# A change to a kernel

A Trainium2 kernel in raw Bass. Each change is traced through the code before it is run; then its result is given, and at the end why.

## The inputs

From the reference program:

~~~python
kernel_name = 'mk_gnn_resnorm_d1_gnn_r64_a62aba'
_drawn_inputs = setup_inputs
def setup_inputs(seed: int=0):
    np.random.seed(seed)
    _w = jnp.asarray
    def _rec_inputs():
        import jax
        import jax.numpy as jnp
        _gk = jax.random.key(seed)
        x = -0.0003713 + 1 * jax.random.normal(jax.random.fold_in(_gk, 1), (100000, 128), jnp.float32)
        src = jax.random.randint(jax.random.fold_in(_gk, 2), (50000,), 0, 100000, jnp.int32)
        dst = jnp.minimum((100000 * jax.random.uniform(jax.random.fold_in(_gk, 3), (50000,)) ** 2.0).astype(jnp.int32), 99999)
        _o = jnp.argsort(dst, stable=True)
        src = src[_o]
        dst = dst[_o]
        edge_attr_64 = 0.000155561 + 1.00019 * jax.random.normal(jax.random.fold_in(_gk, 11), (50000, 64), jnp.float32)
        return (x, src, dst, edge_attr_64)
    x, src, dst, edge_attr_64 = _rec_inputs()
    def _L0_gnn_setup():
        import jax, jax.numpy as jnp
        import numpy as np
        N, E, D, ED = (100000, 9375, 128, 64)
        RMS_EPS = 1.1920929e-07
        DEG_POWER = 0.5
        key = jax.random.key(seed)
        ks = jax.random.split(key, 12)
        s = 0.05
        return {'x': jax.random.normal(ks[0], (N, D), jnp.float32), 'edge_index': jax.random.randint(ks[1], (2, E), 0, N, jnp.int32), 'edge_attr': jax.random.normal(ks[2], (E, ED), jnp.float32), 'W1n': jax.random.normal(ks[3], (D, D), jnp.float32) * s, 'b1n': jnp.zeros((D,), jnp.float32), 'W2n': jax.random.normal(ks[4], (D, D), jnp.float32) * s, 'b2n': jnp.zeros((D,), jnp.float32), 'W1e': jax.random.normal(ks[5], (ED, D), jnp.float32) * s, 'b1e': jnp.zeros((D,), jnp.float32), 'W2e': jax.random.normal(ks[6], (D, D), jnp.float32) * s, 'b2e': jnp.zeros((D,), jnp.float32), 'gin_eps': jnp.float32(0.0), 'rms_w': jnp.ones((D,), jnp.float32)}
    _L0_gnn_all = _L0_gnn_setup()
    _L0_gnn_in = {k: v for k, v in _L0_gnn_all.items() if k in ('W1n', 'b1n', 'W2n', 'b2n', 'W1e', 'b1e', 'W2e', 'b2e', 'gin_eps', 'rms_w')}
    del _L0_gnn_all
    return {'x': x, 'src': src, 'dst': dst, 'edge_attr_64': edge_attr_64, 'L0_gnn_W1n': _L0_gnn_in['W1n'], 'L0_gnn_b1n': _L0_gnn_in['b1n'], 'L0_gnn_W2n': _L0_gnn_in['W2n'], 'L0_gnn_b2n': _L0_gnn_in['b2n'], 'L0_gnn_W1e': _L0_gnn_in['W1e'], 'L0_gnn_b1e': _L0_gnn_in['b1e'], 'L0_gnn_W2e': _L0_gnn_in['W2e'], 'L0_gnn_b2e': _L0_gnn_in['b2e'], 'L0_gnn_gin_eps': _L0_gnn_in['gin_eps'], 'L0_gnn_rms_w': _L0_gnn_in['rms_w']}
def setup_inputs(seed=0):
    import zlib
    import numpy as np
    out = dict(_drawn_inputs(seed))
    spreads = {'L0_gnn_b1n': (0.0, 0.413),
     'L0_gnn_b2n': (0.0, 0.1),
     'L0_gnn_b1e': (0.0, 2.0),
     'L0_gnn_b2e': (0.0, 2.0),
     'L0_gnn_rms_w': (1.0, 0.2)}
    factors = {'edge_attr_64': 6.833, 'L0_gnn_W1e': 6.826, 'L0_gnn_W2e': 5.415}
    for name, (base, spread) in spreads.items():
        noise = np.random.default_rng([zlib.crc32(name.encode()), seed]).standard_normal(out[name].shape)
        drawn = base * np.exp(spread * noise) if base else spread * noise
        out[name] = jnp.asarray(drawn.astype(out[name].dtype))
    for name, factor in factors.items():
        out[name] = (out[name] * factor).astype(out[name].dtype)
    return out
~~~

## The kernel

This version passes the check below. Parts that the changes do not touch are left out, as marked.

~~~python
import concourse.bass as bass
from concourse import mybir
from contextlib import ExitStack
class Count:
    def __init__(self, i, per, base, first=1):
        self.i, self.per, self.base, self.first = i, per, base, first
    def __add__(self, k):
        return Count(self.i, self.per, self.base + k, self.first)
    def __sub__(self, k):
        return Count(self.i, self.per, self.base - k, self.first)
    def __mul__(self, k):
        return Count(self.i, self.per * k, self.base * k, self.first)
    def __floordiv__(self, k):
        assert self.per % k == 0
        return Count(self.i, self.per // k, self.base // k, self.first)
    def value(self):
        return self.i * self.per + self.base if self.base >= 0 else self.i * self.per - -self.base
def build(nc, x, src, dst, edge_attr, W1n, b1n, W2n, b2n, W1e, b1e, W2e, b2e, gin_eps, rms_w, out):
    f32 = mybir.dt.float32
    bf16 = mybir.dt.bfloat16
    f16 = mybir.dt.float16
    i32 = mybir.dt.int32
    ALU = mybir.AluOpType
    ACT = mybir.ActivationFunctionType
    P = 128
    N, D = x.shape
    E, ED = edge_attr.shape
    RMS_EPS = 1.1920929e-07
    EPS_FLOOR = 1e-12
    LN_EPS = 1e-05
    TB = 4
    W = TB * P
    T = -(-E // P)
    BATCHES = -(-T // TB)
    BATCHES += BATCHES % 2
    CW = BATCHES * TB
    LAST_P = E - (P - 1) * T
    FIN_B, FIN_J = (T - 1) // TB, (T - 1) % TB
    assert 0 < LAST_P < T and FIN_B == BATCHES - 1 and FIN_J < TB - 1
    NO_NODE = 2 * N
    XS = 40
    SR = 4
    EB = 4
    DR = 4
    TEMPS = 8
    DRAIN = 7
    XN_FREE = 20
    ROWS = (P - 1) // 16 * 16
    SKIP = 1000000.0
    BIG = 65536.0
    HIGH = -(-N // P)
    HIGH += HIGH % 2
    HCH = -(-HIGH // P)
    DIGIT = 2048
    assert E < 65504 and (N + P) * 2 < 2 ** 24
    NPP = N // P
    NREM = N - NPP * P
    BN = 16
    SPB = BN // TB
    BLOCKS = -(-(NPP + 1) // BN)
    LASTC = NPP - (BLOCKS - 1) * BN
    assert 0 < LASTC < BN
    STEPS = SPB * BLOCKS
    XR, AR = 4, 4
    RR, ZR = 4, 16
    OUT_LAG = 6
    OR = 4
    SPLIT = BLOCKS - 4
    agg_d = nc.dram_tensor("agg_scratch", (N + P, D), f32)
    agg_rows = agg_d[:, :]
    high_d = nc.dram_tensor("src_high_scratch", (CW * P,), f16)
    with ExitStack() as ctx:
        def sb(name, shape, dt=f32):
            return ctx.enter_context(nc.sbuf_tensor(name, shape, dt))
        def sem(name):
            return ctx.enter_context(nc.semaphore(name))
        def sems(name, n):
            return [sem(f"{name}{i}") for i in range(n)]
        ident = sb("ident", [P, P])
        iota_i = sb("iota_i", [P, HIGH], i32)
        iota_h = sb("iota_h", [P, HIGH], f16)
# ... lines 82 to 101 left out
        def sb(name, shape, dt=f32):
            return early.enter_context(nc.sbuf_tensor(name, shape, dt))
        xs = sb("xs", [P, XS, TB, D])
        src_x = sb("src_x", [P, CW], i32)
# ... lines 106 to 109 left out
        src_lo = sb("src_lo", [P, CW])
        cont = sb("cont", [P, T])
        dd = sb("dd", [P, T])
        src_hi = sb("src_hi", [P, CW])
        high_b = sb("high_b", [BATCHES, W], f16)
        zeros = sb("zeros", [P, BN, D])
        digits = sb("digits", [P, HCH, 2, P], f16)
        ea = sb("ea", [P, 2, EB * TB, ED])
        highq = sb("highq", [P, 2, EB * W], f16)
        picks = sb("picks", [P, 2, HCH, W], f16)
        deg = sb("deg", [P, DR, TB])
        ds = sb("ds", [P, 2, TB])
# ... lines 122 to 141 left out
        def sb(name, shape, dt=f32):
            return counting.enter_context(nc.sbuf_tensor(name, shape, dt))
        hi_i = sb("hi_i", [P, T], i32)
        lo_i = sb("lo_i", [P, T], i32)
        src_hi_i = sb("src_hi_i", [P, CW], i32)
        src_lo_i = sb("src_lo_i", [P, CW], i32)
        oh_hi = sb("oh_hi", [P, 2, TB, HIGH], f16)
        steps = sb("steps", [P, 2, TB, P], f16)
        counting.close()
        summing = early.enter_context(ExitStack())
        def sb(name, shape, dt=f32):
            return summing.enter_context(nc.sbuf_tensor(name, shape, dt))
        cnt = sb("cnt", [P, HCH * P])
        sums_t = sb("sums_t", [P, HCH, P])
        cnt2 = sb("cnt2", [P, HCH, P])
        cnt_i = sb("cnt_i", [P, HCH * P], i32)
        digit_i = sb("digit_i", [P, 2, HCH * P], i32)
        summing.close()
        def sb(name, shape, dt=f32):
            return early.enter_context(nc.sbuf_tensor(name, shape, dt))
        picked = sb("picked", [P, TB, 2, P])
        eaT = sb("eaT", [ED, 2, W])
        he = sb("he", [P, 2, W])
        msg = sb("msg", [P, 2, TB, D])
        sums = sb("sums", [P, 2, TB, D])
        scaled = sb("scaled", [P, SR, TB, D])
        early.close()
        def sb(name, shape, dt=f32):
            return persistent.enter_context(nc.sbuf_tensor(name, shape, dt))
        res = sb("res", [P, RR, TB, D])
        on = sb("on", [P, OR, BN, D])
# ... lines 173 to 192 left out
        ps = [ctx.enter_context(nc.psum_tensor(f"bank{i}", [P, 512], f32)) for i in range(8)]
# ... lines 194 to 209 left out
        src_parts = sem("src_parts")
# ... lines 211 to 230 left out
        first_counted = sem("first_counted")
        second_counted = sem("second_counted")
# ... lines 233 to 253 left out
        out_sent = sems("out_sent", OR)
# ... lines 255 to 274 left out
        fin_ready = sem("fin_ready")
        fin_last = sem("fin_last")
        offset_ready = sem("offset_ready")
        fin_dve = sem("fin_dve")
# ... lines 279 to 282 left out
        def at(n):
            return n.value() if isinstance(n, Count) else n
        def need(eng, s, value):
            if isinstance(value, Count):
                assert value.per * value.first + value.base > 0
            if not (isinstance(value, int) and value <= 0):
                eng.wait_ge(s, at(value))
        def apart(eng, passed):
            eng.sem_inc(passed, 1)
        def run(eng, total, unroll, step, tail=0, head=1, peel=0, begin=0):
            rounds = total // unroll - peel
            for n in range(begin, head * unroll):
                step(n, n % unroll)
            with eng.Fori(head, rounds) as i:
                for u in range(unroll):
                    step(Count(i, unroll, u, head), u)
            for n in range(rounds * unroll, total + tail):
                step(n, n % unroll)
        def live(n, total):
            return not isinstance(n, int) or 0 <= n < total
        def late(B):
            return isinstance(B, int) and B >= BLOCKS - 2
        def block_loads(B, ring):
            return (B // ring + 1 + (isinstance(B, int) and B == BLOCKS - 1)) * 16
        def ag_landed(B, slot):
            return block_loads(B, AR) - 16 * (slot == 0)
        def place(n, u):
            return n // SPB, (u // SPB) % XR, (u // SPB) % AR, (u % SPB) * TB
        ZERO_FIRST, ZERO_THEN = 8, 20
        ZERO_AHEAD = len(agg_zeroed)
        ZERO_DMAS = BLOCKS + 2
        EA_TAIL = BATCHES - LAST_P // (EB * TB) * EB
        WEIGHTS = 8
        def ea_rows(b):
            return max(0, min(EB * TB, LAST_P - b * EB * TB))
        def ea_dmas(b):
            return 1 if ea_rows(b) == EB * TB else 3 if ea_rows(b) else 2
        def ea_loaded(b):
            if isinstance(b, Count):
                return (b // (2 * EB) + 1) * 16
            return 16 * sum(ea_dmas(k) for k in range(b // EB % 2, b // EB + 1, 2))
        def plain(b):
            return min(TB, T - 1 - b * TB)
        x_main = x[0:NPP * P, :].rearrange("(p i) d -> p i d", p=P)
        ag_main = agg_d[0:NPP * P, :].rearrange("(p i) d -> p i d", p=P)
        out_main = out[0:NPP * P, :].rearrange("(p i) d -> p i d", p=P)
        @block.sync
        def _(sp):
            sp.dma_start(src_x[:, 0:LAST_P], bass.AP(src.tensor, 0, [[T, P], [1, LAST_P]])).then_inc(src_in, 16)
            sp.wait_ge(src_padded, 1)
            sp.dma_start(src_x[0:ROWS, LAST_P:T], bass.AP(src.tensor, LAST_P, [[T, ROWS], [1, T - LAST_P]])
                         ).then_inc(src_in, 16)
            sp.dma_start(src_x[ROWS:P - 1, LAST_P:T],
                         bass.AP(src.tensor, ROWS * T + LAST_P, [[T, P - 1 - ROWS], [1, T - LAST_P]])).then_inc(src_in, 16)
            sp.wait_ge(zero_set, 1)
            def zero(first, last):
                for k in range(first, min(last, BLOCKS)):
                    c, w = k * BN, min(BN, NPP - k * BN)
                    need(sp, agg_zeroed[k % ZERO_AHEAD], 16 * (k // ZERO_AHEAD))
                    sp.dma_start(ag_main[:, c:c + w, :], zeros[:, 0:w, :]).then_inc(agg_zeroed[k % ZERO_AHEAD], 16)
# ... lines 343 to 358 left out
            def row_loads(b):
                n = min(EB, BATCHES - b * EB) * W
                need(sp, picks_ready, (b - 1) * EB)
                sp.dma_start(highq[:, b % 2, 0:n],
                             high_d[b * EB * W:b * EB * W + n].rearrange("(o c) -> o c", o=1).partition_broadcast(P)
                             ).then_inc(highq_in[b % 2], 16)
            def edge_loads(b):
                s, first, w, v = b % 2, b * EB * TB, min(EB * TB, T - b * EB * TB), ea_rows(b)
                def rows(lo, hi, n):
                    sp.dma_start(ea[lo:hi, s, 0:n, :].rearrange("p t d -> p (t d)"),
                                 bass.AP(edge_attr.tensor, (lo * T + first) * ED, [[T * ED, hi - lo], [1, n * ED]])
                                 ).then_inc(ea_in[s], 16)
# ... lines 371 to 382 left out
            zero(ZERO_THEN, BLOCKS)
            sp.dma_start(agg_d[NPP * P:N, :], zeros[0:NREM, 0, :]).then_inc(agg_zeroed[BLOCKS % ZERO_AHEAD], 16)
            sp.dma_start(agg_d[N:N + P, :], zeros[:, 0, :]).then_inc(agg_zeroed[(BLOCKS + 1) % ZERO_AHEAD], 16)
            for b in range(2, -(-BATCHES // EB)):
                edge_loads(b)
                row_loads(b)
            def load_block(tile, slot, whole, view, B, landed):
                if isinstance(B, int) and B == BLOCKS - 1:
                    sp.dma_start(tile[:, slot, 0:LASTC, :], view[:, B * BN:NPP, :]).then_inc(landed, 16)
                    sp.dma_start(tile[0:NREM, slot, LASTC, :], whole[NPP * P:N, :]).then_inc(landed, 16)
                else:
                    sp.dma_start(tile[:, slot, :, :], view[:, bass.ds(at(B * BN), BN), :]).then_inc(landed, 16)
            sp.wait_ge(msg_ready, BATCHES - XN_FREE)
            for B in range(XR):
# ... lines 397 to 400 left out
            def node_block(B, u):
                if live(B, BLOCKS):
                    if not isinstance(B, int) or B > 0:
                        need(sp, cT_done, (B - AR + 1) * SPB)
                        load_block(ag, u % AR, agg_d, ag_main, B, ag_in[u % AR])
                    if not isinstance(B, int) or B >= XR:
                        sp.wait_ge(xsc_ready, at((B - XR + 1) * SPB))
                        load_block(xn, u % XR, x, x_main, B, xn_in[u % XR])
                C, o = B - OUT_LAG, (u - OUT_LAG) % OR
                if live(C, BLOCKS):
                    if isinstance(C, int) and C == BLOCKS - 1:
                        for k in range(SPB):
                            c, w = k * TB, min(TB, LASTC - k * TB)
                            sp.wait_ge(fin_ready, C * SPB + min(k + 1, SPB - 1))
                            sp.wait_ge(fin_dve, k + 1)
                            sp.wait_ge(fin_last, C * SPB + min(k + 1, SPB - 1))
                            sp.dma_start(out_main[:, C * BN + c:C * BN + c + w, :], on[:, o, c:c + w, :]
                                         ).then_inc(out_sent[o], 16)
                        sp.dma_start(out[NPP * P:N, :], on[0:NREM, o, LASTC, :]).then_inc(out_sent[o], 16)
                    else:
                        need(sp, fin_ready, (C + 1) * SPB)
                        need(sp, fin_last, (C + 1) * SPB)
                        sp.dma_start(out_main[:, bass.ds(at(C * BN), BN), :], on[:, o, :, :]).then_inc(out_sent[o], 16)
            run(sp, BLOCKS, XR, node_block, tail=OUT_LAG, head=2)
            for o in range(OR):
                blocks = len(range(o, BLOCKS, OR))
                sp.wait_ge(out_sent[o], 16 * (blocks + SPB * int((BLOCKS - 1) % OR == o)))
        @block.gpsimd
        def _(pool):
            pool.memset(src_x[:, LAST_P:CW], 0).then_inc(src_padded, 1)
            pool.memset(ident[:, :], 0.0).then_inc(consts, 1)
            pool.memset(low_m[:, :], 1.0).then_inc(consts, 1)
            pool.memset(up_m[:, :], 1.0).then_inc(consts, 1)
            pool.iota(iota_i[:, :], pattern=[[1, HIGH]], base=0, channel_multiplier=0).then_inc(consts, 1)
            pool.wait_ge(consts, 3)
            pool.affine_select(out=ident[:, :], in_=ident[:, :], compare_op=ALU.not_equal, fill=1.0, base=0,
                               pattern=[[-1, P]], channel_multiplier=1).then_inc(ident_s, 1)
            pool.iota(high_i[:, :], pattern=[[P, HCH]], base=0, channel_multiplier=1).then_inc(consts, 1)
            pool.iota(gidx_i[:, :], pattern=[[1, T]], base=1, channel_multiplier=T).then_inc(consts, 1)
            pool.iota(fin_no_i[:, :], pattern=[[1, 1]], base=N, channel_multiplier=1).then_inc(consts, 1)
# ... lines 441 to 445 left out
            def gather(t):
                b, j = t // TB, t % TB
                if b == XS - TEMPS and j == 0:
                    pool.wait_ge(lists_ready, 1)
                if b >= XS and j == 0:
                    pool.wait_ge(msg_ready, b - XS + 1)
                pool.indirect_dma_start(out=xs[:, b % XS, j, :], out_offset=None, in_=x,
                                        in_offset=bass.IndirectOffsetOnAxis(ap=src_x[:, t:t + 1], axis=0)
                                        ).then_inc(xs_in[b % XS], 16)
            def scatter(t):
                b, j = t // TB, t % TB
                pool.wait_ge(scaled_ready, t + 1)
                pool.indirect_dma_start(out=agg_rows,
                                        out_offset=bass.IndirectOffsetOnAxis(ap=sca_i[:, t:t + 1], axis=0),
                                        in_=scaled[:, b % SR, j, :], in_offset=None,
                                        bounds_check=N - 1, oob_is_err=False).then_inc(scattered[b % SR], 16)
# ... lines 462 to 479 left out
            def node_step(n, u):
                m, s = n - 6, (u - 6) % 4
                if live(m, STEPS):
# ... lines 483 to 489 left out
                    last.then_inc(xsc_ready, 1)
                m, v = n - 18, (u - 18) % ZR
                if live(m, STEPS):
                    B, o, h = m // SPB, ((u - 18) // SPB) % OR, ((u - 18) % SPB) * TB
                    tiles = range(TB - 1 if not isinstance(B, int) or B < SPLIT else 2)
                    if isinstance(B, int) and B == BLOCKS - 1:
                        tiles = range(2, 2 + int(m < STEPS - 1))
                    if h == 0:
                        pool.wait_ge(mean_ready, at(B + 1))
                        pool.wait_ge(rstd_ready, at(B + 1))
                        need(pool, out_sent[o], B // OR * 16)
                        apart(pool, pool_passed)
                    for j in tiles:
# ... lines 503 to 505 left out
                    if tiles:
                        last.then_inc(fin_ready, 1)
            run(pool, STEPS, SPB * XR, node_step, tail=18, head=3)
        @block.scalar
        def _(act):
# ... lines 511 to 517 left out
            act.wait_ge(consts, 4)
            act.activation(iota_h[:, :], iota_i[:, :], ACT.Copy).then_inc(iota_set, 1)
            act.wait_ge(src_parts, 1)
            act.activation(src_hi[:, :], src_hi_i[:, :], ACT.Copy).then_inc(src_cols, 1)
            act.activation(src_lo[:, :], src_lo_i[:, :], ACT.Copy).then_inc(src_cols, 1)
            act.wait_ge(high_turned, 1)
            act.activation(high_b[:, :], ps[2][0:BATCHES, :], ACT.Copy).then_inc(high_ready, 1)
            act.wait_ge(dst_cols, 1)
            act.wait_ge(iota_set, 1)
            def count_step(b, u):
                s = u % 2
                need(act, counted, b - 1)
                for j in range(TB):
                    act.activation(steps[:, s, j, :], iota_h[:, 0:P], ACT.Sign,
                                   bias=dst_step[:, bass.ds(at(b * TB + j), 1)]).then_inc(steps_ready, 1)
            run(act, BATCHES, 2, count_step)
            act.wait_ge(dst_in, 48)
            act.wait_ge(before_in, 32)
            act.activation(dst_f[:, :], dst_x[:, :], ACT.Copy).then_inc(dst_set, 1)
            act.wait_ge(lengths_ready, 2)
            act.activation(dd[:, :], length[:, :], ACT.Sqrt).then_inc(dd_ready, 1)
            act.activation(fin_dd[:, :], fin_len[:, :], ACT.Sqrt).then_inc(dd_ready, 1)
            def take_inputs(b, u):
                act.wait_ge(eaT_done, at(b + 1))
                need(act, h_done, b - 1)
                act.activation(eaT[:, u % 2, :], ps[2][0:ED, :], ACT.Copy).then_inc(eaT_ready, 1)
            def edge_step(b, u):
                if live(b, BATCHES):
# ... lines 546 to 549 left out
                if live(m, BATCHES):
                    act.wait_ge(msg_ready, at(m + 1))
                    act.wait_ge(ds_ready, at(m + 1))
                    need(act, summed, (m - 1) * TB)
                    for j in range(TB):
                        last = act.activation(ps[6 + r][:, j * P:(j + 1) * P], msg[:, r, j, :], ACT.Copy,
                                              scale=ds[:, r, j:j + 1])
                    last.then_inc(weighed, 1)
                if live(b + 1, BATCHES):
# ... lines 559 to 578 left out
            def root_variance(k, c):
                act.wait_ge(variance_ready, at(k + 1))
                need(act, rstd_ready, k - 1)
                act.activation(spread[:, c % 2, :], variance[:, c % 2, :], ACT.Sqrt, bias=ln_eps[:, 0:1],
                               scale=1.0 / D).then_inc(spread_ready, 1)
            def node_step(n, u):
# ... lines 585 to 591 left out
                if live(m, STEPS):
                    act.wait_ge(cT_done, at(m + 1))
                    need(act, hn_done, m - 1)
                    act.activation(cT[:, s, :], ps[s][:, :], ACT.Copy).then_inc(cT_ready, 1)
                m, s = n - 3, (u - 3) % 2
                if live(m, STEPS):
# ... lines 598 to 607 left out
                if live(m, STEPS):
# ... lines 609 to 614 left out
                    last.then_inc(ssq_ready, 1)
                m, v = n - 20, (u - 20) % ZR
                if live(m, STEPS):
                    B, o, h = m // SPB, ((u - 20) // SPB) % OR, ((u - 20) % SPB) * TB
                    share = 1 if not isinstance(B, int) or B < SPLIT else 2 if B < BLOCKS - 1 else int(m < STEPS - 1)
                    act.wait_ge(offset_ready, at(B + 1))
                    if h == 0:
                        need(act, out_sent[o], B // OR * 16)
                    for j in range(TB - share, TB):
                        last = act.activation(on[:, o, h + j, :], z[:, v, j, :], ACT.Identity,
                                              bias=offset[:, v // SPB, h + j:h + j + 1],
                                              scale=rstd[:, v // SPB, h + j:h + j + 1])
                    if share:
                        last.then_inc(fin_last, 1)
            run(act, STEPS, SPB * XR, node_step, tail=20, head=3)
        @block.vector
        def _(dve):
            done = [0]
            def link(ins):
                done[0] += 1
                ins.then_inc(dchain, 1)
                dve.wait_ge(dchain, done[0])
# ... lines 637 to 643 left out
            dve.wait_ge(dst_in, 48)
            dve.tensor_scalar(hi_i[:, :], dst_x[:, 1:T + 1], 7, None, ALU.arith_shift_right)
            link(dve.tensor_scalar(lo_i[:, :], dst_x[:, 1:T + 1], P - 1, None, ALU.bitwise_and))
            dve.tensor_copy(dst_hi[:, 0:T], hi_i[:, :])
            dve.tensor_scalar(dst_step[:, 0:T], lo_i[:, :], -1.0, 0.5, ALU.mult, ALU.add).then_inc(dst_cols, 1)
            dve.wait_ge(src_in, 48)
            dve.tensor_scalar(src_hi_i[:, :], src_x[:, :], 7, None, ALU.arith_shift_right)
            dve.tensor_scalar(src_lo_i[:, :], src_x[:, :], P - 1, None, ALU.bitwise_and).then_inc(src_parts, 1)
            dve.wait_ge(iota_set, 1)
            dve.wait_ge(dst_cols, 1)
            def count_step(b, u):
                s = u % 2
                need(dve, counted, b - 1)
                for j in range(TB):
                    dve.tensor_scalar(oh_hi[:, s, j, :], iota_h[:, :], dst_hi[:, bass.ds(at(b * TB + j), 1)], None,
                                      ALU.is_equal).then_inc(high_hot, 1)
# ... lines 660 to 670 left out
            for k in range(1, 3):
                link(dve.scalar_tensor_tensor(bias_p[:, 0, :, :], bias_p[:, k, :, :], ident[0:3, k:k + 1],
                                              bias_p[:, 0, :, :], ALU.mult, ALU.add))
            dve.tensor_copy(bias[0:3, :, :, :], bias_p[:, 0, :, :].unsqueeze(2).to_broadcast([3, 2, TB, D])
                            ).then_inc(bias_ready, 1)
            dve.wait_ge(counted, BATCHES)
            dve.memset(cnt[:, HIGH:HCH * P], 0.0)
            dve.tensor_copy(cnt[:, 0:512], ps[0][:, :])
            dve.tensor_copy(cnt[:, 512:HIGH], ps[1][:, 0:HIGH - 512]).then_inc(cnt_ready, 1)
            def pick_column(b, c):
                return dve.tensor_scalar(picks[:, b % 2, c, :], highq[:, b // EB % 2, b % EB * W:(b % EB + 1) * W], high_no[:, c:c + 1], None, ALU.is_equal)
            def pick_columns(b):
                dve.wait_ge(highq_in[0], 16)
                for c in range(HCH):
                    last = pick_column(b, c)
                last.then_inc(picks_ready, 1)
            pick_columns(0)
            dve.wait_ge(cnt_turned, 1)
            sums_flat = sums_t[:, :, :].rearrange("p c l -> p (c l)")
            dve.tensor_copy(sums_flat[:, 0:512], ps[4][:, :])
            link(dve.tensor_copy(sums_flat[:, 512:HCH * P], ps[5][:, 0:HCH * P - 512]))
            dve.tensor_tensor(cnt2[:, :, 0], sums_t[:, :, 0], sums_t[:, :, P - 1], ALU.add)
            link(dve.tensor_tensor(cnt2[:, :, 1:P], sums_t[:, :, 1:P], sums_t[:, :, 0:P - 1], ALU.subtract))
            link(dve.tensor_scalar(cnt_i[:, :], cnt2[:, :, :].rearrange("p c l -> p (c l)"), 0.5, None, ALU.mult))
            dve.tensor_scalar(digit_i[:, 0, :], cnt_i[:, :], DIGIT - 1, None, ALU.bitwise_and)
            link(dve.tensor_scalar(digit_i[:, 1, :], cnt_i[:, :], 65536 - DIGIT, None, ALU.bitwise_and))
            for d in range(2):
                last = dve.tensor_copy(digits[:, :, d, :], digit_i[:, d, :].rearrange("p (c l) -> p c l", l=P))
            last.then_inc(digits_ready, 1)
            dve.wait_ge(dst_set, 1)
            link(dve.tensor_copy(gidx[:, :], gidx_i[:, :]))
# ... lines 702 to 711 left out
            dve.tensor_copy(rows_b[:, 1, :], start[:, T - 1:T].to_broadcast([P, P]))
            dve.tensor_copy(rows_b[:, 2, :], edge3[:, 0:1].to_broadcast([P, P])).then_inc(ends_ready, 1)
            dve.memset(cont[:, 0:1], 0.0)
            dve.memset(sums[:, 1, TB - 1, :], 0.0)
# ... lines 716 to 746 left out
            dve.tensor_scalar(dd[:, :], dd[:, :], eps_inv[:, 0:1], None, ALU.mult)
            dve.tensor_scalar(fin_dd[:, :], fin_dd[:, :], eps_inv[:, 0:1], None, ALU.mult).then_inc(dd_scaled, 1)
            dve.wait_ge(src_cols, 2)
            def degree(b, j):
                if j == 0:
                    dve.wait_ge(first_counted, b + 1)
                    need(dve, ds_ready, b - DR + 1)
                if j == TB // 2:
                    dve.wait_ge(second_counted, b + 1)
                bank, c = ps[j // (TB // 2)], j % (TB // 2) * 2 * P
                return dve.scalar_tensor_tensor(picked[:, j, :, :], iota_h[:, 0:P].unsqueeze(1).to_broadcast([P, 2, P]),
                                                src_lo[:, b * TB + j:b * TB + j + 1],
                                                bank[:, c:c + 2 * P].rearrange("p (d l) -> p d l", l=P),
                                                ALU.is_equal, ALU.mult, accum_out=deg[:, b % DR, j:j + 1])
            def floor_degrees(b):
                dve.wait_ge(deg_picked, b + 1)
                dve.tensor_scalar(deg[:, b % DR, :], deg[:, b % DR, :], 1.0, None, ALU.max).then_inc(deg_floored, 1)
            def invert_degrees(b):
                dve.wait_ge(deg_floored, b + 1)
                dve.reciprocal(deg[:, b % DR, :], deg[:, b % DR, :]).then_inc(deg_ready, 1)
            def sum_tile(b, j):
                s, t = b % 2, b * TB + j
                if j == 0:
                    dve.wait_ge(weighed, b + 1)
                    need(dve, scaled_ready, (b - 1) * TB)
                need(dve, summed, t)
                dve.scalar_tensor_tensor(sums[:, s, j, :], sums[:, (s - (j == 0)) % 2, (j - 1) % TB, :],
                                         cont[:, t:t + 1], ps[6 + s][:, j * P:(j + 1) * P],
                                         ALU.mult, ALU.add).then_inc(summed, 1)
            def messages(b):
                s = b % 2
                short = 16 * (TB - 1 - FIN_J) if b == FIN_B else 0
                dve.wait_ge(xs_in[b % XS], (b // XS + 1) * 16 * TB - short)
                dve.wait_ge(m_done, b + 1)
                need(dve, weighed, b - 1)
                dve.tensor_tensor(msg[:, s, :, :].rearrange("p j d -> p (j d)"), ps[4 + s][:, :],
                                  xs[:, b % XS, :, :].rearrange("p j d -> p (j d)"), ALU.add).then_inc(msg_ready, 1)
            for b in range(BATCHES + 4):
                picking, found, mixed, adding = b + 1 < BATCHES, 0 <= b - 1 < BATCHES, 0 <= b - 2 < BATCHES, b >= 4
                if picking:
                    dve.wait_ge(highq_in[(b + 1) // EB % 2], ((b + 1) // (2 * EB) + 1) * 16)
                    need(dve, second_counted, b)
                for c in range(HCH):
                    if picking:
                        column = pick_column(b + 1, c)
                        if c == HCH - 1:
                            column.then_inc(picks_ready, 1)
                    if found:
# ... lines 795 to 802 left out
                    if b < BATCHES:
                        if c == 4:
                            degree(b, 0)
                        if c == 5:
                            degree(b, 1).then_inc(first_picked, 1)
                    if adding and 2 <= c < 2 + TB and (b - 4) * TB + c - 2 < T:
                        sum_tile(b - 4, c - 2)
                    if mixed and c == HCH - 1:
                        messages(b - 2)
            dve.tensor_copy(ps[6][:, :].rearrange("p (j d) -> p j d", d=D),
                            rms_b[:, :].unsqueeze(1).to_broadcast([P, TB, D])).then_inc(w_set, 1)
            dve.wait_ge(w_set, 1)
            def invert_spread(k, c):
                dve.wait_ge(spread_ready, at(k + 1))
                need(dve, fin_last, (k - 3) * SPB)
                dve.reciprocal(rstd[:, c, :], spread[:, c % 2, :]).then_inc(rstd_ready, 1)
            def set_offset(k, c):
                dve.wait_ge(rstd_ready, at(k + 1))
                dve.tensor_tensor(offset[:, c, :], neg_mean[:, c, :], rstd[:, c, :], ALU.mult
                                  ).then_inc(offset_ready, 1)
            def node_step(n, u):
# ... lines 824 to 871 left out
                k, c = (n - 17) // SPB, ((u - 17) // SPB) % 4
                if u % SPB == 1 and live(k, BLOCKS) and not late(k):
                    invert_spread(k, c)
                k, c = (n - 18) // SPB, ((u - 18) // SPB) % 4
                if u % SPB == 2 and live(k, BLOCKS) and not late(k):
                    set_offset(k, c)
                if n == STEPS + 11:
                    for k in range(BLOCKS - 2, BLOCKS):
                        invert_spread(k, k % 4)
                        set_offset(k, k % 4)
                m, v = n - 7, (u - 7) % ZR
                if live(m, STEPS):
                    dve.wait_ge(xsc_ready, at(m + 1))
                    dve.wait_ge(q_ready, at(m + 1))
                    need(dve, fin_ready, m - ZR + 1)
                    need(dve, fin_last, m - ZR + 1)
                    dve.tensor_tensor(z[:, v, :, :].rearrange("p j d -> p (j d)"), ps[7][:, :],
                                      xsc[:, v % 2, :, :].rearrange("p j d -> p (j d)"), ALU.add).then_inc(z_ready, 1)
                m, v = n - 18, (u - 18) % ZR
                if isinstance(m, int) and (BLOCKS - 1) * SPB <= m < STEPS:
                    B, o, h = m // SPB, ((u - 18) // SPB) % OR, ((u - 18) % SPB) * TB
                    dve.wait_ge(rstd_ready, B + 1)
                    need(dve, out_sent[o], B // OR * 16)
                    for j in range(2):
                        last = dve.tensor_scalar(on[:, o, h + j, :], z[:, v, j, :],
                                                 neg_mean[:, v // SPB, h + j:h + j + 1],
                                                 rstd[:, v // SPB, h + j:h + j + 1], ALU.add, ALU.mult)
                    last.then_inc(fin_dve, 1)
            run(dve, STEPS, SPB * XR, node_step, tail=18, head=2)
        @block.tensor
        def _(pe):
            pe.wait_ge(ident_s, 1)
# ... lines 904 to 908 left out
            def count_step(b, u):
                s = u % 2
                for j in range(TB):
                    pe.wait_ge(high_hot, at(b * TB + j + 1))
                    pe.wait_ge(steps_ready, at(b * TB + j + 1))
                    first = isinstance(b, int) and b == 0 and j == 0
                    end = isinstance(b, int) and b == BATCHES - 1 and j == TB - 1
                    pe.matmul(ps[0][:, :], steps[:, s, j, :], oh_hi[:, s, j, 0:512], start=first, stop=end)
                    last = pe.matmul(ps[1][:, 0:HIGH - 512], steps[:, s, j, :], oh_hi[:, s, j, 512:HIGH],
                                     start=first, stop=end)
                last.then_inc(counted, 1)
            run(pe, BATCHES, 2, count_step, peel=1)
            pe.wait_ge(cnt_ready, 1)
            for c in range(HCH):
                last = pe.transpose(ps[4 + c // 4][:, (c % 4) * P:(c % 4 + 1) * P], cnt[:, c * P:(c + 1) * P],
                                    ident[:, :])
            last.then_inc(cnt_turned, 1)
            pe.wait_ge(wts_in, 16 * WEIGHTS)
            pe.wait_ge(digits_ready, 1)
            def pick_counts(b, s, half):
                pe.wait_ge(picks_ready, at(b + 1))
                need(pe, deg_picked if half else first_picked, b)
                for j in range(TB // 2):
                    e = (half * TB // 2 + j) * P
                    for c in range(HCH):
                        last = pe.matmul(ps[half][:, j * 2 * P:(j + 1) * 2 * P], picks[:, s, c, e:e + P],
                                         digits[:, c, :, :].rearrange("p d l -> p (d l)"), start=c == 0,
                                         stop=c == HCH - 1)
                last.then_inc(second_counted if half else first_counted, 1)
            def turn_inputs(b, u):
                pe.wait_ge(ea_in[u // EB % 2], at(ea_loaded(b)))
                apart(pe, pe_passed)
                for j in range(TB):
                    last = pe.transpose(ps[2][0:ED, j * P:(j + 1) * P], ea[:, u // EB % 2, u % EB * TB + j, :],
                                        ident[:, :])
                last.then_inc(eaT_done, 1)
# ... lines 945 to 975 left out
            pe.matmul(ps[2][:, 0:D], same[:, :], sums[:, FIN_B % 2, FIN_J, :], start=True, stop=True
                      ).then_inc(fin_summed, 1)
            def node_step(n, u):
                m, s = n - 4, (u - 4) % 2
                if live(m, STEPS):
# ... lines 981 to 989 left out
                if live(m, STEPS):
                    B, xsl, asl, h = place(m, u - 1)
                    pe.wait_ge(xn_in[xsl], at(block_loads(B, XR)))
                    need(pe, cT_ready, m - 1)
                    for j in range(TB):
# ... lines 995 to 1010 left out
_INS = ['x', 'src', 'dst', 'edge_attr_64', 'L0_gnn_W1n', 'L0_gnn_b1n', 'L0_gnn_W2n', 'L0_gnn_b2n', 'L0_gnn_W1e',
        'L0_gnn_b1e', 'L0_gnn_W2e', 'L0_gnn_b2e', 'L0_gnn_gin_eps', 'L0_gnn_rms_w']
def kernel(**inputs):
# ... lines 1014 to 1019 left out
    for name in _INS:
# ... lines 1021 to 1023 left out
        args.append(nc.dram_tensor(f"in_{name}", a.shape, _mybir.dt.from_np(a.dtype), kind="ExternalInput").ap())
    out = nc.dram_tensor("out_0", arrays["in_x"].shape, _mybir.dt.float32, kind="ExternalOutput").ap()
# ... lines 1026 to 1029 left out
~~~

## The check

Each version is built for the chip and then run in the instruction-level simulator with its race detector on. The run must end, and the outputs must be finite and agree with the reference within bounds. A version can fail by a data race, a semaphore race, a deadlock, NaN or inf, wrong values, a read of memory that it has not written, or a refusal by the build. The simulator fills memory that was never written with NaN and refuses most reads of bytes that still belong to an earlier tile.

## Change 1, to the kernel above

~~~diff
--- before.py
+++ after.py
@@ -50,7 +50,8 @@
     BIG = 65536.0
     HIGH = -(-N // P)
     HIGH += HIGH % 2
-    HCH = -(-HIGH // P)
+    LOW = 2 * P
+    HCH = -(-HIGH // LOW)
     DIGIT = 2048
     assert E < 65504 and (N + P) * 2 < 2 ** 24
     NPP = N // P
@@ -113,7 +114,7 @@
         src_hi = sb("src_hi", [P, CW])
         high_b = sb("high_b", [BATCHES, W], f16)
         zeros = sb("zeros", [P, BN, D])
-        digits = sb("digits", [P, HCH, 2, P], f16)
+        digits = sb("digits", [P, HCH, 2, LOW], f16)
         ea = sb("ea", [P, 2, EB * TB, ED])
         highq = sb("highq", [P, 2, EB * W], f16)
         picks = sb("picks", [P, 2, HCH, W], f16)
@@ -151,15 +152,16 @@
         summing = early.enter_context(ExitStack())
         def sb(name, shape, dt=f32):
             return summing.enter_context(nc.sbuf_tensor(name, shape, dt))
-        cnt = sb("cnt", [P, HCH * P])
-        sums_t = sb("sums_t", [P, HCH, P])
-        cnt2 = sb("cnt2", [P, HCH, P])
-        cnt_i = sb("cnt_i", [P, HCH * P], i32)
-        digit_i = sb("digit_i", [P, 2, HCH * P], i32)
+        cnt = sb("cnt", [P, HCH * LOW])
+        sums_t = sb("sums_t", [P, 2 * HCH, P])
+        cnt2 = sb("cnt2", [P, 2 * HCH, P])
+        cnt_i = sb("cnt_i", [P, HCH * LOW], i32)
+        digit_i = sb("digit_i", [P, 2, HCH * LOW], i32)
         summing.close()
         def sb(name, shape, dt=f32):
             return early.enter_context(nc.sbuf_tensor(name, shape, dt))
-        picked = sb("picked", [P, TB, 2, P])
+        picked = sb("picked", [P, TB, 2, LOW], f16)
+        weights = sb("weights", [P, 2, TB, D])
         eaT = sb("eaT", [ED, 2, W])
         he = sb("he", [P, 2, W])
         msg = sb("msg", [P, 2, TB, D])
@@ -313,6 +315,7 @@
         ZERO_DMAS = BLOCKS + 2
         EA_TAIL = BATCHES - LAST_P // (EB * TB) * EB
         WEIGHTS = 8
+        COUNTS = (0, 1, 6, 7)
         def ea_rows(b):
             return max(0, min(EB * TB, LAST_P - b * EB * TB))
         def ea_dmas(b):
@@ -326,6 +329,11 @@
         x_main = x[0:NPP * P, :].rearrange("(p i) d -> p i d", p=P)
         ag_main = agg_d[0:NPP * P, :].rearrange("(p i) d -> p i d", p=P)
         out_main = out[0:NPP * P, :].rearrange("(p i) d -> p i d", p=P)
+        def store_step(eng, B, o, k):
+            c, w = k * TB, min(TB, LASTC - k * TB)
+            eng.wait_ge(fin_dve, SPB + k + 1)
+            eng.wait_ge(fin_last, B * SPB + min(k + 1, SPB - 1))
+            eng.dma_start(out_main[:, B * BN + c:B * BN + c + w, :], on[:, o, c:c + w, :]).then_inc(out_sent[o], 16)
         @block.sync
         def _(sp):
             sp.dma_start(src_x[:, 0:LAST_P], bass.AP(src.tensor, 0, [[T, P], [1, LAST_P]])).then_inc(src_in, 16)
@@ -409,17 +417,15 @@
                 C, o = B - OUT_LAG, (u - OUT_LAG) % OR
                 if live(C, BLOCKS):
                     if isinstance(C, int) and C == BLOCKS - 1:
-                        for k in range(SPB):
-                            c, w = k * TB, min(TB, LASTC - k * TB)
-                            sp.wait_ge(fin_ready, C * SPB + min(k + 1, SPB - 1))
-                            sp.wait_ge(fin_dve, k + 1)
-                            sp.wait_ge(fin_last, C * SPB + min(k + 1, SPB - 1))
-                            sp.dma_start(out_main[:, C * BN + c:C * BN + c + w, :], on[:, o, c:c + w, :]
-                                         ).then_inc(out_sent[o], 16)
+                        for k in range(SPB // 2):
+                            store_step(sp, C, o, k)
+                        sp.wait_ge(fin_dve, 2 * SPB)
                         sp.dma_start(out[NPP * P:N, :], on[0:NREM, o, LASTC, :]).then_inc(out_sent[o], 16)
                     else:
                         need(sp, fin_ready, (C + 1) * SPB)
                         need(sp, fin_last, (C + 1) * SPB)
+                        if late(C):
+                            sp.wait_ge(fin_dve, SPB)
                         sp.dma_start(out_main[:, bass.ds(at(C * BN), BN), :], on[:, o, :, :]).then_inc(out_sent[o], 16)
             run(sp, BLOCKS, XR, node_block, tail=OUT_LAG, head=2)
             for o in range(OR):
@@ -493,7 +499,7 @@
                     B, o, h = m // SPB, ((u - 18) // SPB) % OR, ((u - 18) % SPB) * TB
                     tiles = range(TB - 1 if not isinstance(B, int) or B < SPLIT else 2)
                     if isinstance(B, int) and B == BLOCKS - 1:
-                        tiles = range(2, 2 + int(m < STEPS - 1))
+                        tiles = ()
                     if h == 0:
                         pool.wait_ge(mean_ready, at(B + 1))
                         pool.wait_ge(rstd_ready, at(B + 1))
@@ -552,7 +558,7 @@
                     act.wait_ge(ds_ready, at(m + 1))
                     need(act, summed, (m - 1) * TB)
                     for j in range(TB):
-                        last = act.activation(ps[6 + r][:, j * P:(j + 1) * P], msg[:, r, j, :], ACT.Copy,
+                        last = act.activation(weights[:, r, j, :], msg[:, r, j, :], ACT.Copy,
                                               scale=ds[:, r, j:j + 1])
                     last.then_inc(weighed, 1)
                 if live(b + 1, BATCHES):
@@ -616,7 +622,7 @@
                 m, v = n - 20, (u - 20) % ZR
                 if live(m, STEPS):
                     B, o, h = m // SPB, ((u - 20) // SPB) % OR, ((u - 20) % SPB) * TB
-                    share = 1 if not isinstance(B, int) or B < SPLIT else 2 if B < BLOCKS - 1 else int(m < STEPS - 1)
+                    share = 1 if not isinstance(B, int) or B < SPLIT else 2 if B < BLOCKS - 2 else 1 if B < BLOCKS - 1 else 2 if m < STEPS - 1 else 0
                     act.wait_ge(offset_ready, at(B + 1))
                     if h == 0:
                         need(act, out_sent[o], B // OR * 16)
@@ -627,6 +633,8 @@
                     if share:
                         last.then_inc(fin_last, 1)
             run(act, STEPS, SPB * XR, node_step, tail=20, head=3)
+            for k in range(SPB // 2, SPB):
+                store_step(act, BLOCKS - 1, (BLOCKS - 1) % OR, k)
         @block.vector
         def _(dve):
             done = [0]
@@ -647,8 +655,8 @@
             dve.tensor_copy(dst_hi[:, 0:T], hi_i[:, :])
             dve.tensor_scalar(dst_step[:, 0:T], lo_i[:, :], -1.0, 0.5, ALU.mult, ALU.add).then_inc(dst_cols, 1)
             dve.wait_ge(src_in, 48)
-            dve.tensor_scalar(src_hi_i[:, :], src_x[:, :], 7, None, ALU.arith_shift_right)
-            dve.tensor_scalar(src_lo_i[:, :], src_x[:, :], P - 1, None, ALU.bitwise_and).then_inc(src_parts, 1)
+            dve.tensor_scalar(src_hi_i[:, :], src_x[:, :], 8, None, ALU.arith_shift_right)
+            dve.tensor_scalar(src_lo_i[:, :], src_x[:, :], LOW - 1, None, ALU.bitwise_and).then_inc(src_parts, 1)
             dve.wait_ge(iota_set, 1)
             dve.wait_ge(dst_cols, 1)
             def count_step(b, u):
@@ -674,7 +682,7 @@
             dve.tensor_copy(bias[0:3, :, :, :], bias_p[:, 0, :, :].unsqueeze(2).to_broadcast([3, 2, TB, D])
                             ).then_inc(bias_ready, 1)
             dve.wait_ge(counted, BATCHES)
-            dve.memset(cnt[:, HIGH:HCH * P], 0.0)
+            dve.memset(cnt[:, HIGH:HCH * LOW], 0.0)
             dve.tensor_copy(cnt[:, 0:512], ps[0][:, :])
             dve.tensor_copy(cnt[:, 512:HIGH], ps[1][:, 0:HIGH - 512]).then_inc(cnt_ready, 1)
             def pick_column(b, c):
@@ -688,14 +696,14 @@
             dve.wait_ge(cnt_turned, 1)
             sums_flat = sums_t[:, :, :].rearrange("p c l -> p (c l)")
             dve.tensor_copy(sums_flat[:, 0:512], ps[4][:, :])
-            link(dve.tensor_copy(sums_flat[:, 512:HCH * P], ps[5][:, 0:HCH * P - 512]))
+            link(dve.tensor_copy(sums_flat[:, 512:HCH * LOW], ps[5][:, :]))
             dve.tensor_tensor(cnt2[:, :, 0], sums_t[:, :, 0], sums_t[:, :, P - 1], ALU.add)
             link(dve.tensor_tensor(cnt2[:, :, 1:P], sums_t[:, :, 1:P], sums_t[:, :, 0:P - 1], ALU.subtract))
             link(dve.tensor_scalar(cnt_i[:, :], cnt2[:, :, :].rearrange("p c l -> p (c l)"), 0.5, None, ALU.mult))
             dve.tensor_scalar(digit_i[:, 0, :], cnt_i[:, :], DIGIT - 1, None, ALU.bitwise_and)
             link(dve.tensor_scalar(digit_i[:, 1, :], cnt_i[:, :], 65536 - DIGIT, None, ALU.bitwise_and))
             for d in range(2):
-                last = dve.tensor_copy(digits[:, :, d, :], digit_i[:, d, :].rearrange("p (c l) -> p c l", l=P))
+                last = dve.tensor_copy(digits[:, :, d, :], digit_i[:, d, :].rearrange("p (c l) -> p c l", l=LOW))
             last.then_inc(digits_ready, 1)
             dve.wait_ge(dst_set, 1)
             link(dve.tensor_copy(gidx[:, :], gidx_i[:, :]))
@@ -753,10 +761,10 @@
                     need(dve, ds_ready, b - DR + 1)
                 if j == TB // 2:
                     dve.wait_ge(second_counted, b + 1)
-                bank, c = ps[j // (TB // 2)], j % (TB // 2) * 2 * P
-                return dve.scalar_tensor_tensor(picked[:, j, :, :], iota_h[:, 0:P].unsqueeze(1).to_broadcast([P, 2, P]),
+                return dve.scalar_tensor_tensor(picked[:, j, :, :],
+                                                iota_h[:, 0:LOW].unsqueeze(1).to_broadcast([P, 2, LOW]),
                                                 src_lo[:, b * TB + j:b * TB + j + 1],
-                                                bank[:, c:c + 2 * P].rearrange("p (d l) -> p d l", l=P),
+                                                ps[COUNTS[j]][:, :].rearrange("p (d l) -> p d l", l=LOW),
                                                 ALU.is_equal, ALU.mult, accum_out=deg[:, b % DR, j:j + 1])
             def floor_degrees(b):
                 dve.wait_ge(deg_picked, b + 1)
@@ -771,7 +779,7 @@
                     need(dve, scaled_ready, (b - 1) * TB)
                 need(dve, summed, t)
                 dve.scalar_tensor_tensor(sums[:, s, j, :], sums[:, (s - (j == 0)) % 2, (j - 1) % TB, :],
-                                         cont[:, t:t + 1], ps[6 + s][:, j * P:(j + 1) * P],
+                                         cont[:, t:t + 1], weights[:, s, j, :],
                                          ALU.mult, ALU.add).then_inc(summed, 1)
             def messages(b):
                 s = b % 2
@@ -786,8 +794,8 @@
                 if picking:
                     dve.wait_ge(highq_in[(b + 1) // EB % 2], ((b + 1) // (2 * EB) + 1) * 16)
                     need(dve, second_counted, b)
-                for c in range(HCH):
-                    if picking:
+                for c in range(3 + TB):
+                    if picking and c < HCH:
                         column = pick_column(b + 1, c)
                         if c == HCH - 1:
                             column.then_inc(picks_ready, 1)
@@ -807,7 +815,7 @@
                             degree(b, 1).then_inc(first_picked, 1)
                     if adding and 2 <= c < 2 + TB and (b - 4) * TB + c - 2 < T:
                         sum_tile(b - 4, c - 2)
-                    if mixed and c == HCH - 1:
+                    if mixed and c == 2 + TB:
                         messages(b - 2)
             dve.tensor_copy(ps[6][:, :].rearrange("p (j d) -> p j d", d=D),
                             rms_b[:, :].unsqueeze(1).to_broadcast([P, TB, D])).then_inc(w_set, 1)
@@ -872,8 +880,10 @@
                 k, c = (n - 17) // SPB, ((u - 17) // SPB) % 4
                 if u % SPB == 1 and live(k, BLOCKS) and not late(k):
                     invert_spread(k, c)
+                    if isinstance(k, int) and k == BLOCKS - 3:
+                        set_offset(k, c)
                 k, c = (n - 18) // SPB, ((u - 18) // SPB) % 4
-                if u % SPB == 2 and live(k, BLOCKS) and not late(k):
+                if u % SPB == 2 and live(k, BLOCKS) and not late(k) and not (isinstance(k, int) and k == BLOCKS - 3):
                     set_offset(k, c)
                 if n == STEPS + 11:
                     for k in range(BLOCKS - 2, BLOCKS):
@@ -887,17 +897,17 @@
                     need(dve, fin_last, m - ZR + 1)
                     dve.tensor_tensor(z[:, v, :, :].rearrange("p j d -> p (j d)"), ps[7][:, :],
                                       xsc[:, v % 2, :, :].rearrange("p j d -> p (j d)"), ALU.add).then_inc(z_ready, 1)
-                m, v = n - 18, (u - 18) % ZR
-                if isinstance(m, int) and (BLOCKS - 1) * SPB <= m < STEPS:
-                    B, o, h = m // SPB, ((u - 18) // SPB) % OR, ((u - 18) % SPB) * TB
+                m, v = n - 20, (u - 20) % ZR
+                if late(m // SPB) and m < STEPS:
+                    B, o, h = m // SPB, ((u - 20) // SPB) % OR, ((u - 20) % SPB) * TB
                     dve.wait_ge(rstd_ready, B + 1)
                     need(dve, out_sent[o], B // OR * 16)
-                    for j in range(2):
+                    for j in (0, 1) if B == BLOCKS - 1 else (2,):
                         last = dve.tensor_scalar(on[:, o, h + j, :], z[:, v, j, :],
                                                  neg_mean[:, v // SPB, h + j:h + j + 1],
                                                  rstd[:, v // SPB, h + j:h + j + 1], ALU.add, ALU.mult)
                     last.then_inc(fin_dve, 1)
-            run(dve, STEPS, SPB * XR, node_step, tail=18, head=2)
+            run(dve, STEPS, SPB * XR, node_step, tail=20, head=2)
         @block.tensor
         def _(pe):
             pe.wait_ge(ident_s, 1)
@@ -919,8 +929,9 @@
                 last.then_inc(counted, 1)
             run(pe, BATCHES, 2, count_step, peel=1)
             pe.wait_ge(cnt_ready, 1)
-            for c in range(HCH):
-                last = pe.transpose(ps[4 + c // 4][:, (c % 4) * P:(c % 4 + 1) * P], cnt[:, c * P:(c + 1) * P],
+            for c in range(2 * HCH):
+                last = pe.transpose(ps[4 + c // 4][:, (c % 4) * P:(c % 4 + 1) * P],
+                                    cnt[:, :].rearrange("p (h b) -> p b h", b=2)[:, c % 2, c // 2 * P:(c // 2 + 1) * P],
                                     ident[:, :])
             last.then_inc(cnt_turned, 1)
             pe.wait_ge(wts_in, 16 * WEIGHTS)
@@ -929,9 +940,9 @@
                 pe.wait_ge(picks_ready, at(b + 1))
                 need(pe, deg_picked if half else first_picked, b)
                 for j in range(TB // 2):
-                    e = (half * TB // 2 + j) * P
+                    tile = half * TB // 2 + j
                     for c in range(HCH):
-                        last = pe.matmul(ps[half][:, j * 2 * P:(j + 1) * 2 * P], picks[:, s, c, e:e + P],
+                        last = pe.matmul(ps[COUNTS[tile]][:, :], picks[:, s, c, tile * P:(tile + 1) * P],
                                          digits[:, c, :, :].rearrange("p d l -> p (d l)"), start=c == 0,
                                          stop=c == HCH - 1)
                 last.then_inc(second_counted if half else first_counted, 1)
~~~

### Trace

1. Hunks in diff order.
- `LOW = 256`; `HCH` falls from 7 to 4.
- `digits` is [P,4,2,256] f16. `cnt`, `sums_t`, `cnt2`, `cnt_i` and `digit_i` are resized. `picked` becomes f16 with 256 columns, and `weights` is a new SBUF tile.
- `COUNTS = (0,1,6,7)`; `store_step` is new.
- SP tail: steps 0 and 1 of the last block plus the remainder, and a `fin_dve` wait for the block before it.
- Pool: no tiles in the last block. ACT: output goes to `weights`, new `share`, stores 2 and 3.
- DVE: shift 8, mask 255, wider memset, copy and digit views, `degree` banks, `sum_tile` source, a loop of 7, `set_offset` moved for one block, `fin_dve` work at n-20.
- PE: eight strided transposes; one bank per tile in `pick_counts`.

2. Constants: T=391, BATCHES=98, HIGH=782, NPP=781, NREM=32, BLOCKS=49, LASTC=13, STEPS=196, SPLIT=45. The largest `src>>8` is 390, and four chunks of 128 reach 511. `high_i` steps by P per chunk, which still numbers the high rows. The f16 values 0..390 and 0..255 are exact. `iota_h[:, 0:LOW]` lies inside 782 columns.

3. Is the histogram laid out correctly? Column 2h+b of `cnt` goes to transpose c = 2*(h//128)+b, partition h%128. `sums_t` then flattens to chunk*256 + b*128 + l, so its low eight bits are b*128+l, exactly `src & 255`. c=0..3 fill bank 4 and c=4..7 fill bank 5, so `ps[5][:, :]` is 512 written columns. The difference is still taken inside each 128-wide block, matching the sign trick, whose steps remain 128 wide. The memset covers 782..1023, so the odd column of the last used chunk is defined. `l=LOW` in the digits view gives the same order.

4. Do the reused addresses stay ordered? Offsets in the shared region: `cnt` 0..4096, `sums_t` to 8192, `cnt2` to 12288, `cnt_i` to 16384, `digit_i` to 24576. Later tiles: `picked` 0..4096, `weights` to 8192, `eaT` to 12288, `he` to 16384, `msg` to 20480, `sums` to 24576. `eaT` covers `cnt2`; ACT writes it after `eaT_done`, and the printed `pe.wait_ge(digits_ready, 1)` stands before `turn_inputs`. `weights` is written after `msg_ready`, later on DVE than every read of `sums_t`. `picked` covers `cnt`, whose PE reads end at `cnt_turned`. The printed overlaps close. Early space changes by +512 -6144 +4096 = -1536 bytes, so fit is not a concern.

5. `pick_counts`: tile 0 to bank 0, tile 1 to 1, tile 2 to 6, tile 3 to 7, each 512 fp32 columns, one full bank, within the Trainium skill's one-bank rule for a matmul ("PSUM — Partial Sum Buffer"). Can PE write a bank DVE reads? For b=1 half 0 waits `first_picked` 1, incremented by `degree(0,1)` after `degree(0,0)` on the same in-order engine, so banks 0 and 1 are both free. Half 1 waits `deg_picked`, whose increment is in the left-out lines 795 to 802; its name and the printed `floor_degrees` wait put it after the last degree. For b=97 the pattern is the same.

6. Banks 6 and 7 used to hold the ACT products. Is a printed use left? ACT now writes `weights`, and `sum_tile` reads `weights[:, s, j, :]` after `weighed >= b+1`. Overwrite: batch m waits `summed >= (m-1)*4`, all tiles through m-2, the last user of that slot. The `rms_b` copy into `ps[6]` comes after DVE's own degrees. Setup code that may touch banks 6 or 7 (lines 716 to 746 and 945 to 975) is left out and stays a residual risk.

7. `degree`: one PSUM input, f16 output in SBUF, fp32 `accum_out`. Does f16 lose anything? At most one element per digit matches; a low digit is below 2048 and a high digit a multiple of 2048 up to 63488, both exact in f16. Operand shapes are all [128,2,256]. The Trainium skill does not say that an f16 main output with an fp32 accumulator is refused.

8. DVE loop: `range(3 + TB)` is 7, as before, so degrees at c=4,5, sums at 2..5 and messages at 6 keep their places. Picks run at c=0..3, and `picks_ready` increments at 3, after all four columns. Reusing slot (b+1)%2 needs `second_counted >= b`, which is kept.

9. Output shares. B=45,46: Pool 0,1; ACT 2,3. B=47: Pool 0,1; DVE 2; ACT 3. B=48, m=192..194: DVE 0,1; ACT 2,3. m=195: DVE 0,1 gives columns 12 and 13, the last full column and the remainder. No column is missing.

10. Counts: `fin_ready` ends at 192. The printed waits ask at most 192 (SP, C=47) and 180 (DVE z). `fin_last` ends at 195; `store_step` asks 193, 194, 195, 195. `fin_dve` ends at 8; waits ask 4 for block 47, then 5..8. `out_sent[0]` ends at 12*16 + 5*16 = 272, and SP waits 16*(13+4) = 272.

11. Do the DVE steps run late enough? The static tail covers n=192..215. m=188 is at n=208, after both late blocks are inverted at n=207. `rstd_ready >= 48` orders the statistics read, and through variance also z. Inside the Fori `late(m // SPB)` is False for a Count, so `m < STEPS` is not evaluated. z slots of m=188..195 are not rewritten, as no z write follows m=195.

12. `set_offset(46)`: `invert_spread(46)` runs at n=201, the offset follows at once with c=2, and n=202 is excluded. Its `rstd_ready >= 47` is met by the instruction before, and `fin_last >= 172` frees slot 2 from block 42. No double increment.

13. Removing `fin_ready` from the last stores: can Pool's `out_sent[0] >= 192` be met by a block 48 store? Each such store waits `fin_dve >= 5`, and DVE reaches that only after its own wait for 192. So 192 is already reached by blocks 0..44 before any new increment, and the late passage of Pool is harmless. SP and ACT both add to it afterwards; a wait for 192 made then is already met, and SP awaits the total of 272 at the end.

14. Is there a wait cycle? ACT stores after its whole node loop, waiting on DVE. DVE then needs only `out_sent[3] >= 176` and `out_sent[0] >= 192`, from blocks 43 and 44, which SP issues before its block 47 wait on `fin_dve`. ACT may issue DMAs by hardware descriptors, and its own `fin_last` waits order its writes. No cycle appears.

15. Forecast: no printed fault survives. The riskiest new access is the PE write of banks 6 and 7 against DVE's reads, closed by `need(pe, deg_picked if half else first_picked, b)`. Doubt remains over left-out setup uses of those banks and the f16 output beside `accum_out`. A pass is the likelier result.

Verdict before the run: it passes the check (chance of passing: 79 in 100).

### Result

The version passed the check. It also gave the right result on a Trainium2 chip.

## Why change 1 passed

A near version failed with a data race:

~~~text
RaceCondition: Single-core race (core 0)
WRITE(picked) without proper synchronization with prior op WRITE(picked) which is DVE instruction #482, but this WRITE is only synchronized with DVE instructions through #477.
[cut]
~~~

From that version to this one:

~~~diff
--- before.py
+++ after.py
@@ -161,5 +161,5 @@
         def sb(name, shape, dt=f32):
             return early.enter_context(nc.sbuf_tensor(name, shape, dt))
-        picked = sb("picked", [P, 2, 2, LOW])
+        picked = sb("picked", [P, TB, 2, LOW], f16)
         weights = sb("weights", [P, 2, TB, D])
         eaT = sb("eaT", [ED, 2, W])
@@ -762,5 +762,5 @@
                 if j == TB // 2:
                     dve.wait_ge(second_counted, b + 1)
-                return dve.scalar_tensor_tensor(picked[:, j % 2, :, :],
+                return dve.scalar_tensor_tensor(picked[:, j, :, :],
                                                 iota_h[:, 0:LOW].unsqueeze(1).to_broadcast([P, 2, LOW]),
                                                 src_lo[:, b * TB + j:b * TB + j + 1],
~~~

The easiest place to break is `picked`, the scratch output of the degree instruction, whose rows doubled to `LOW` columns. It is written through `picked[:, j, :, :]` in a tile `[P, TB, 2, LOW]`, so the four tiles of a batch have four slots. Slots 0 and 1 return one batch later behind `dve.wait_ge(first_counted, b + 1)`, and PE counts that only after `need(pe, deg_picked if half else first_picked, b)`. Slots 2 and 3 return behind `second_counted` and `deg_picked`; the latter's increment is left out.

The near version had `[P, 2, 2, LOW]` and `j % 2`, so `degree(b, 2)` rewrote the slot of `degree(b, 0)`. Its wait on `second_counted` implies only the picks of batch `b - 1`, since PE's second half of batch `b` asks for `deg_picked` at `b`; this batch's `first_picked` is asked for only before the first half of batch `b + 1`. The message fits: a WRITE(picked) over DVE instruction #482, synchronized only through #477. The pair is likely tile 2 on tile 0, or tile 3 on tile 1.

The rule comes from the message: two DVE writes to the same bytes with no explicit drain between them need a semaphore path, and queue order alone does not count. With f16 the four slots take 4096 bytes per partition, as two fp32 slots would. No printed line reads `picked`; harm on a chip from the near version is not run.

The trace in hindsight. Step 5 carries the most: it quotes the `first_picked` and `deg_picked` waits, but uses them only for banks 0, 1, 6 and 7. The same waits order the reuse of `picked`, which no step examined as write after write; step 4 treats that tile only as an overlap with `cnt`, and step 7 only for f16 range. Recounted and holding: 4096 bytes for `picked`, -1536 bytes early, and 272 for `out_sent[0]`. Steps 5 and 6 rested partly on left-out lines: the increment of `deg_picked` and the setup uses of banks 6 and 7. The result settles both for this build and these inputs, and also step 7's doubt about an f16 output beside `accum_out`.

To carry over. When a scratch output's slots or indexing change, check each rewrite of a slot for a semaphore path from the previous write or an explicit drain between the two, even if both writes are on DVE and nothing reads the tile; a wait that covers only the previous batch does not order two tiles of one batch.
